# A change to a kernel

A Trainium2 kernel in raw Bass. Each change is traced through the code before it is run; then its result is given, and at the end why.

## The inputs

From the reference program:

~~~python
kernel_name = 'mk_xattn_seq_d2_seqx_r4_f3f353'
~~~

The reference program's inputs, by name, type and shape:

~~~text
x: float32 [8, 100, 512]
ctx_2048: float32 [8, 361, 512]
L0_xattn_w_q: float32 [512, 512]
L0_xattn_w_k: float32 [512, 512]
L0_xattn_w_v: float32 [512, 512]
L0_xattn_w_o: float32 [512, 512]
L0_xattn_alpha: float32 []
L1_xattn_ln1_scale: float32 [512]
L1_xattn_ln1_offset: float32 [512]
L1_xattn_wq1: float32 [512, 2048]
L1_xattn_bq1: float32 [2048]
L1_xattn_wk1: float32 [512, 2048]
L1_xattn_bk1: float32 [2048]
L1_xattn_wv1: float32 [512, 2048]
L1_xattn_bv1: float32 [2048]
L1_xattn_wo1: float32 [2048, 512]
L1_xattn_bo1: float32 [512]
L1_xattn_bias_k1: float32 [1, 1, 16, 128]
L1_xattn_bias_v1: float32 [1, 1, 16, 128]
L1_xattn_ln2_scale: float32 [512]
L1_xattn_ln2_offset: float32 [512]
L1_xattn_wq2: float32 [512, 2048]
L1_xattn_bq2: float32 [2048]
L1_xattn_wk2: float32 [512, 2048]
L1_xattn_bk2: float32 [2048]
L1_xattn_wv2: float32 [512, 2048]
L1_xattn_bv2: float32 [2048]
L1_xattn_wo2: float32 [2048, 512]
L1_xattn_bo2: float32 [512]
L1_xattn_bias_k2: float32 [1, 1, 16, 128]
L1_xattn_bias_v2: float32 [1, 1, 16, 128]
L1_xattn_ln_mlp_scale: float32 [512]
L1_xattn_ln_mlp_offset: float32 [512]
L1_xattn_w_fc1: float32 [512, 2048]
L1_xattn_b_fc1: float32 [2048]
L1_xattn_w_fc2: float32 [2048, 512]
L1_xattn_b_fc2: float32 [512]
~~~

## The kernel

This version passes the check below. Parts that the changes do not touch are left out, as marked.

~~~python
from contextlib import ExitStack
import numpy as np
import concourse.bass as bass
from concourse import mybir
F32 = mybir.dt.float32
F32R = mybir.dt.float32r
ACT = mybir.ActivationFunctionType
ALU = mybir.AluOpType
AX_X = mybir.AxisListType.X
P = 128
B, L, D = 8, 100, 512
S = 361
T = S + 1
H = 16
DC = D // P
HALVES = 2
TURNS = HALVES
NB = B // HALVES
N = NB * L
NQ = N // 2
CH = 121
CHUNKS = [(0, CH), (CH, CH), (2 * CH, T - 2 * CH)]
LAYERS = 2
FB = 16
# ... lines 25 to 35 left out
PT_STEP = BLK + 1
# ... lines 37 to 39 left out
PIECES = {
    "start": "q0 q1 k0 q2 k1 k2",
# ... lines 42 to 56 left out
ORDER = [piece for place in PLACES for piece in pieces(place)]
W_AT = {piece: i for i, piece in enumerate(ORDER)}
OUTPUTS = {"q": 1, "k": DC, "v": 1, "o": DC}
R_AT = {piece: sum(OUTPUTS[kind] for kind, _ in ORDER[:i]) for i, piece in enumerate(ORDER)}
R_LAYER = sum(OUTPUTS[kind] for kind, _ in ORDER)
W_LAYER = len(ORDER)
WBUFS = 4
# ... lines 64 to 85 left out
def made_in_order():
    def products(place):
        return [("y", R_AT[piece] + m) for piece in pieces(place) for m in range(OUTPUTS[piece[0]])]
    def attended(k, b):
        return [("u", U_AT[k, b] + part) for part in range(PARTS[k])]
    order, before = products("start"), []
    for k, b in STEPS:
        order += products((k, b, "a")) + products((k, b, "m")) + before + products((k, b, "b"))
        before = attended(k, b)
# ... lines 95 to 99 left out
def build(nc, xT_d, ctxT_d, ctx_d, l0w_d, alpha_d, head_w_d, cols_d, rows_d, norm_d, mlp_w_d, mlp_b_d, out_d):
    s0_d = nc.dram_tensor("s0_scratch", (H * N,), F32).ap()
    diff_d = nc.dram_tensor("diff_scratch", (LAYERS * H, P), F32).ap()
    dv_d = nc.dram_tensor("dv_scratch", (2, LAYERS * H * P), F32).ap()
    with ExitStack() as ctx:
# ... lines 105 to 119 left out
        mlp_b = sb("mlp_b", [P, FB])
        k_dot = sb("k_dot", [P, LAYERS * H])
        s0_bias = sb("s0_bias", [H, LAYERS])
        w0_hi, w0_lo = split("w0", [P, DC, LAYERS * H])
        s0_cols = sb("s0_cols", [P, len(BLOCKS), NB])
        xT = sb("xT", [P, DC, N])
        h_hi, h_lo = split("h", [P, DC, N])
# ... lines 127 to 133 left out
        with ExitStack() as norm:
            sb("before_norm", [P, DC * RING], F32, norm)
            cen = sb("cen", [P, 2, DC, NQ], F32, norm)
            with ExitStack() as squares:
                sq = sb("sq", [P, 2, DC, NQ], F32, squares)
            y_out = sb("y_out", [P, DC, N], F32, norm)
        with ExitStack() as single:
            q2_hi, q2_lo = split("q2", [P, DC, N], single)
            with ExitStack() as before_batches:
                l0w = [sb(f"l0w{j}", [P, DC, D], F32, before_batches) for j in range(4)]
            with ExitStack() as batches:
                x1 = sb("x1", [P, DC, N], F32, batches)
                x1_hi, x1_lo = split("x1", [P, DC, N], batches)
# ... lines 147 to 151 left out
            with ExitStack() as after_queries:
                x0_out = sb("x0_out", [P, DC, N], F32, after_queries)
# ... lines 154 to 161 left out
        with ExitStack() as mlp:
            x_next = sb("x_next", [P, DC, N], F32, mlp)
            sb("before_norm_too", [P, DC * (RING - N)], F32, mlp)
            sb("norm_space", [P, 2 * 9 * NQ], F32, mlp)
            sb("before_g", [P, 2 * N], F32, mlp)
            g_hi, g_lo = split("g", [P, 2, N], mlp)
            mlp_stage2 = sb("mlp_stage2", [P, 2, D], F32, mlp)
            sb("before_w1", [P, NB * RING - 2 * D], F32, mlp)
            w1_hi, w1_lo = split("w1", [P, 2, D], mlp)
# ... lines 171 to 175 left out
        with ExitStack() as layer_start:
            s0_rows = sb("s0_rows", [H, N], F32, layer_start)
# ... lines 178 to 184 left out
        aside_hi, aside_lo = split("aside", [P, N])
# ... lines 186 to 189 left out
        w_hi, w_lo = zip(*[split(f"wbuf{j}", [P, D]) for j in range(WBUFS)])
        stage = [sb(f"stage{j}", [P, D]) for j in range(STAGES)]
        w0 = sb("w0", [P, DC, LAYERS * H])
        psum = ctx.enter_context(nc.psum_tensor("psum", [P, 8, 512], F32))
        bank = [psum[:, j, :] for j in range(8)]
        S_BANK, PT_BANK, M_BANK = 0, 2, 3
# ... lines 196 to 213 left out
        norm_ld, n_mean, n_cen, n_sq, n_var, n_sd, n_rstd, n_scaled, n_hi, n_lo = sems(
            "norm_ld n_mean n_cen n_sq n_var n_sd n_rstd n_scaled n_hi n_lo")
        stage_ld = [sem(f"stage_ld{j}") for j in range(STAGES)]
        w_hi_s, stage_free = sems("w_hi_s stage_free")
        s0_mm, s0_row, s0_out, s0_ld = sems("s0_mm s0_row s0_out s0_ld")
        dv_hi_s, dv_lo_s, dv_out = sems("dv_hi_s dv_lo_s dv_out")
        dv_ld = [sem(f"dv_ld{j}") for j in range(2)]
        y_mm, y_hi, y_done = sems("y_mm y_hi y_done")
# ... lines 222 to 224 left out
        w1_hi_s, w2_hi_s, w1_ready, w2_ready = sems("w1_hi_s w2_hi_s w1_ready w2_ready")
        g_mm, g_gelu, g_hi_s, g_lo_s, m_mm, m_add = sems("g_mm g_gelu g_hi_s g_lo_s m_mm m_add")
# ... lines 227 to 230 left out
        def chunk(ap, c):
            return ap[:, c * P:(c + 1) * P]
        def attended(turn):
            return ((h_hi, h_lo), (x1_hi, x1_lo))[turn]
        def piece(n):
            return slice(n * NQ, (n + 1) * NQ)
        def batch(b):
            return slice(b * L, (b + 1) * L)
        def slot(h):
            return slice(h % SLOTS * L, (h % SLOTS + 1) * L)
        def columns(ap):
            return ap.rearrange("p (b q) -> p b q", q=L)
        def made_queries(h):
            if h in ASIDE:
                return columns(aside_hi[:, :]), columns(aside_lo[:, :])
            return a_hi[:, DC - 1, :, slot(h)], a_lo[:, DC - 1, :, slot(h)]
        def ring(f, rows):
            return slice(f % RING, f % RING + rows)
        def ring_parts(k):
            f0, f1 = BLOCKS[UNITS[k][0]][0], sum(BLOCKS[UNITS[k][-1]])
            turn = min(f1, (f0 // RING + 1) * RING)
            return [(0, turn - f0, ring(f0, turn - f0))] + [(turn - f0, f1 - f0, ring(turn, f1 - turn))] * (f1 > turn)
        def pt_columns(k, x):
            f0, rows = BLOCKS[UNITS[k][x]]
            start = f0 - BLOCKS[UNITS[k][0]][0]
            return slice(start, start + rows)
        def later_out(j, turn, m):
            n = (0, DC, 2 * DC)[j + turn] + m
            return n, bank[1 + n % 3][:, 0:N]
        def norm_at(half, l):
            return half * (LAYERS + 1) + l
        BETWEEN = norm_at(1, 0)
        def mean_of(j, n):
            return bank[5 + n if j == BETWEEN else n][:, 0:NQ]
        def var_of(j, n):
            return bank[5 + n][:, NQ:N] if j == BETWEEN else bank[2 + n][:, 0:NQ]
        def made_bank(kind, n):
            return bank[M_BANK + (M_AT[kind, n] + 2) % MBUFS]
        def n_pieces(j, n):
            return j * 2 + n + 1
        def n_chunks(j, n, c):
            return (j * 2 + n) * DC + c + 1
        def mlp_out(m):
            return bank[(2, 3, 4, 7)[m]][:, 0:N]
        block = ctx.enter_context(nc.Block())
        @block.sync
        def _(sp):
            def load_ctx_columns(use, b):
                sp.dma_start(c_in[:, :, b * T:(b + 1) * T], ctxT_d[use % TURNS * NB + b]).then_inc(ct_ld[b], 16)
            def load_ctx_rows(use, b):
                rows = ctx_d[use % TURNS * NB + b].rearrange("(t p) d -> p t d", p=CH)
                sp.dma_start(r_in[0:CH, 3 * b:3 * b + 3, :], rows).then_inc(cr_ld[b], 16)
            def load_stage(use, src):
                sp.dma_start(stage[use % STAGES][:, :], src).then_inc(stage_ld[use % STAGES], 16)
            def load_key_weights(i):
                if i < KEYS_BEFORE:
                    wait(sp, kw_sum, i - KEYS + 1)
                    sp.dma_start(kb[i % KEYS][:, :], diff_d[i].partition_broadcast(P)).then_inc(kb_ld[i % KEYS], 16)
                    sp.dma_start(key_stage[i % KEYS][:, :], head_w_d[i * 4 + KINDS.index("q")])\
                      .then_inc(kb_ld[i % KEYS], 16)
                else:
                    sp.wait_ge(kw_sum, i)
                    sp.dma_start(kb_late[:, :], diff_d[i].partition_broadcast(P)).then_inc(late_ld, 16)
                    sp.dma_start(key_stage_late[:, :], head_w_d[i * 4 + KINDS.index("q")]).then_inc(late_ld, 16)
            def load_weights(ph, i):
# ... lines 296 to 341 left out
            def load_bias_rows(ph, pair):
                if pair >= 2:
                    sp.wait_ge(y_mm, ph * R_LAYER + R_AT["v", 2 * pair - 3] + 1)
                elif ph > 0:
                    sp.wait_ge(y_mm, ph * R_LAYER)
# ... lines 347 to 353 left out
            for half in range(HALVES):
                for l in range(LAYERS):
# ... lines 356 to 362 left out
                    sp.dma_start(s0_d.rearrange("(h n) -> h n", n=N), s0_rows[:, :]).then_inc(s0_out, 16)
# ... lines 364 to 366 left out
                    rows1 = s0_d[whole * BLK * NB:H * N].rearrange("(p b) -> p b", b=NB)
# ... lines 368 to 379 left out
                for fb in range(FB):
# ... lines 381 to 384 left out
                    elif fb == 2:
                        sp.wait_ge(y_mm, (ph + 1) * R_LAYER)
                        if half + 1 < HALVES:
                            sp.dma_start(x_next[:, :, :], out_d[1]).then_inc(xn_ld, 16)
                    elif fb >= 4:
                        sp.wait_ge(w2_ready, half * FB + fb - 3)
# ... lines 391 to 396 left out
                for m in range(DC):
                    sp.wait_ge(m_add, half * FB * DC + (DC * (FB - 1) + m + 1))
# ... lines 399 to 401 left out
        def _(pool):
# ... lines 403 to 427 left out
            def split_weights(ph, i):
                use = ph * W_LAYER + i
                held = stage[use % STAGES][:, :]
                hi, lo = w_hi[i % WBUFS][:, :], w_lo[i % WBUFS][:, :]
                pool.wait_ge(stage_ld[use % STAGES], use // STAGES * 16 + 16)
                if i >= WBUFS:
                    user = ORDER[i - WBUFS]
                    pool.wait_ge(y_mm, ph * R_LAYER + R_AT[user] + OUTPUTS[user[0]])
                elif ph > 0:
                    user = ORDER[W_LAYER - WBUFS + i]
                    pool.wait_ge(y_mm, (ph - 1) * R_LAYER + R_AT[user] + OUTPUTS[user[0]])
                copy(hi, held).then_inc(w_hi_s, 1)
                pool.wait_ge(w_hi_s, ph * W_LAYER + i + 1)
                nc.gpsimd.tensor_tensor(lo, held, hi.bitcast(F32), ALU.subtract).then_inc(stage_free, 1)
# ... lines 442 to 446 left out
            for half in range(HALVES):
                for l in range(LAYERS):
                    ph = half * LAYERS + l
                    for i in range(W_LAYER):
                        if norm_at(half, l) == BETWEEN and i == STAGES:
                            pool.wait_ge(n_lo, n_chunks(BETWEEN, 0, DC - 1))
# ... lines 453 to 459 left out
                            nc.gpsimd.memset(pb3[:, :, :].bitcast(F32), 0.0).then_inc(rows_clear, 1)
                        split_weights(ph, i)
                pool.wait_ge(y_mm, ph * R_LAYER + R_AT["v", H - 1] + 1)
                def w1_low(k):
                    pool.wait_ge(w1_hi_s, half * FB + k + 1)
                    nc.gpsimd.tensor_tensor(w1_lo[:, k % 2, :], mlp_stage[k % 4][:, 0, :],
                                            w1_hi[:, k % 2, :].bitcast(F32), ALU.subtract).then_inc(w1_ready, 1)
                def w2_low(k):
                    pool.wait_ge(w2_hi_s, half * FB + k + 1)
                    nc.gpsimd.tensor_tensor(w2_lo[:, k % 2, :], mlp_stage[k % 4][:, 1, :],
                                            w2_hi[:, k % 2, :].bitcast(F32), ALU.subtract).then_inc(w2_ready, 1)
                again = half + 1 < HALVES
                w1_low(0)
                w2_low(0)
                w1_low(1)
                for fb in range(FB):
                    if fb + 2 < FB:
                        w1_low(fb + 2)
                    if fb + 1 < FB:
                        w2_low(fb + 1)
                    if again and fb in CTX_ROWS_AT:
                        ctx_rows_lo(TURNS, CTX_ROWS_AT.index(fb))
        @block.tensor
        def _(pe):
            def mm3(out, a_h, a_l, x_hi, x_lo, start=True, stop=True):
# ... lines 485 to 499 stand in the diff
                return mm
            def key_bias():
                pe.wait_ge(kdot_done, 1)
                pe.wait_ge(lu_copied, TURNS * NB)
                for l in range(LAYERS):
                    mm = pe.matmul(bank[7][0:H, l:l + 1], k_dot[:, l * H:(l + 1) * H], mean_w[:, 0:1])
                mm.then_inc(b0_mm, 1)
            def single_head():
                def weights(j, c):
                    pe.wait_ge(l0w_ld[j * DC + c], 32)
                    for g in range(DC):
                        mm = pe.matmul(bank[j * DC + g], chunk(l0w[2 * j][:, c, :], g), l0w[2 * j + 1][:, c, :],
                                       start=(c == 0), stop=(c == DC - 1))
                        if c == DC - 1:
                            mm.then_inc(lw_mm, 1)
                def queries0():
                    pe.wait_ge(x_lo_s, 1)
                    pe.wait_ge(lw_lo, DC)
                    for m in range(DC):
                        product(bank[m][:, 0:N], lambda c: chunk(qk_hi[:, c, :], m), lambda c: chunk(qk_lo[:, c, :], m),
                                lambda c: h_hi[:, c, :], lambda c: h_lo[:, c, :]).then_inc(lq_mm, 1)
                def queries1(m):
                    n, out = later_out(0, 0, m)
                    pe.wait_ge(x_lo_s, 2)
                    wait(pe, lr_done, n - 2)
                    product(out, lambda c: chunk(qk_hi[:, c, :], m), lambda c: chunk(qk_lo[:, c, :], m),
                            lambda c: x1_hi[:, c, :], lambda c: x1_lo[:, c, :]).then_inc(lr_mm, 1)
                def outputs(turn, m):
# ... lines 528 to 531 left out
                    product(out, lambda c: chunk(vo_hi[:, c, :], m), lambda c: chunk(vo_lo[:, c, :], m),
                            lambda c: u_hi[:, c, :], lambda c: u_lo[:, c, :]).then_inc(lr_mm, 1)
                def scores0(g):
# ... lines 535 to 542 left out
                    product(bank[4 + g % 2][0:L, 0:T], lambda c: q2_hi[:, c, batch(b)], lambda c: q2_lo[:, c, batch(b)],
                            lambda c: c_hi[:, c, ctx_b], lambda c: c_lo[:, c, ctx_b]).then_inc(ls_mm, 1)
                def turn_probs0(g):
# ... lines 546 to 549 left out
                    for t, (t0, rows) in enumerate(CHUNKS):
                        mm = pe.transpose(bank[6][0:rows, t * L:(t + 1) * L], prob0[0:L, g % 2, t0:t0 + rows], ident[0:L, 0:L])
                    mm.then_inc(lp_mm, 1)
                def attend0(g):
# ... lines 554 to 559 left out
                    for t, (_, rows) in enumerate(CHUNKS):
                        mm = mm3(bank[7][0:L, :], p0_hi[0:rows, g % 2, t, :], p0_lo[0:rows, g % 2, t, :],
                                 r_hi[0:rows, 3 * b + t, :], r_lo[0:rows, 3 * b + t, :], start=(t == 0), stop=(t == 2))
                    mm.then_inc(lu_mm, 1)
                def turned(g):
                    pe.wait_ge(lu_copied, g + 1)
                    wait(pe, lu_lo, g)
                    for m in range(DC):
                        mm = pe.transpose(bank[0][:, m * L:(m + 1) * L], chunk(u_rows[0:L, g % 2, :], m), ident[0:L, 0:L])
                    mm.then_inc(lt_mm, 1)
                for c in range(DC):
                    weights(0, c)
                for c in range(DC - 1):
                    weights(1, c)
                queries0()
                weights(1, DC - 1)
# ... lines 576 to 621 left out
            def mean_sums(j, x, added):
                for c in range(DC):
                    added(c)
                    for n in range(2):
                        mm = pe.matmul(mean_of(j, n), mean_w[:, :], x[:, c, piece(n)], start=(c == 0), stop=(c == DC - 1))
                        if c == DC - 1:
                            mm.then_inc(n_mean, 1)
            def keep_busy(count, out=bank[4]):
                for _ in range(count):
                    pe.matmul(out[:, 0:P], mean_w[:, :], mean_w[:, :], start=True, stop=True)
            def square_sums(j):
                if j == BETWEEN:
                    pe.wait_ge(n_cen, n_chunks(j, 1, DC - 1))
                else:
                    keep_busy(BUSY_AT_CENTRE)
                for n in range(2):
                    for c in range(DC):
                        pe.wait_ge(n_sq, n_chunks(j, n, c))
                        mm = pe.matmul(var_of(j, n), mean_w[:, :], sq[:, n, c, :], start=(c == 0), stop=(c == DC - 1))
                    mm.then_inc(n_var, 1)
            def layer(half, l):
                ph = half * LAYERS + l
                j = norm_at(half, l)
                if j != BETWEEN:
                    if ph == 0:
                        mean_sums(j, xT, lambda c: pe.wait_ge(lr_done, 2 * DC + max(c, 1) + 1))
                    else:
                        mean_sums(j, xT, lambda c: pe.wait_ge(y_done, (ph - 1) * R_LAYER + R_AT["o", H - 1] + c + 1))
                    square_sums(j)
                    keep_busy(BUSY_AT_ROOTS)
                def free_bank(kind, n):
                    at = M_AT[kind, n] - MBUFS
                    if at >= 0:
                        user, before = MADE[at]
                        if user == "y":
                            pe.wait_ge(y_done, ph * R_LAYER + before + 1)
                        else:
                            pe.wait_ge(u_lo, ph * U_LAYER + before + 1)
                    return made_bank(kind, n)
                def output(kind, h, m=0):
                    return free_bank("y", R_AT[kind, h] + m)[:, 0:N]
                def weights(kind, h):
# ... lines 664 to 682 stand in the diff
                            lambda c: h_hi[:, c, :], lambda c: h_lo[:, c, :]).then_inc(y_mm, 1)
                def through_keys(h):
                    hi, lo = weights("k", h)
                    pe.wait_ge(y_done, ph * R_LAYER + R_AT["q", h] + 1)
                    q_hi, q_lo = made_queries(h)
                    for m in range(DC):
                        mm3(output("k", h, m), chunk(hi, m), chunk(lo, m), q_hi, q_lo).then_inc(y_mm, 1)
                def values(h):
                    k = UNIT_OF[h]
                    last = ph * U_LAYER + U_AT[k, NB - 1]
                    pe.wait_ge(pb_hi, ph * len(STEPS) + STEPS.index((k, NB - 1)) + 1)
                    pe.wait_ge(pb_lo, ph * len(STEPS) + STEPS.index((k, NB - 1)) + 1)
                    hi, lo = weights("v", h)
                    out = output("v", h)
                    for c in range(DC):
                        if c % (DC // PARTS[k]) == 0:
                            pe.wait_ge(u_lo, last + c * PARTS[k] // DC + 1)
                        mm3(out, chunk(hi, c), chunk(lo, c), a_hi[:, c, :, slot(h)], a_lo[:, c, :, slot(h)],
                            start=(c == 0), stop=False)
                    pe.wait_ge(dv_ld[h // 2 % 2], (ph * (H // 4) + h // 4 + 1) * 48)
                    pe.matmul(out, dv3[:, h // 2 % 2, h % 2 * P:(h % 2 + 1) * P], pb3[:, :, slot(h)], start=False, stop=True)\
                        .then_inc(y_mm, 1)
                def project(h):
                    hi, lo = weights("o", h)
                    pe.wait_ge(y_done, ph * R_LAYER + R_AT["v", h] + 1)
                    for m in range(DC):
                        mm3(output("o", h, m), chunk(hi, m), chunk(lo, m), a_hi[:, 0, :, slot(h)], a_lo[:, 0, :, slot(h)])\
                            .then_inc(y_mm, 1)
# ... lines 711 to 713 left out
                def scores(k, b, x):
# ... lines 715 to 720 left out
                    product(bank[S_BANK + i % 2][0:rows, 0:T], lambda c: a_hi[:, c, b, ring(f0, rows)],
                            lambda c: a_lo[:, c, b, ring(f0, rows)], lambda c: c_hi[:, c, ctx_b],
                            lambda c: c_lo[:, c, ctx_b]).then_inc(s_mm, 1)
                def turn_probs(k, b, x):
                    i = S_AT[k, b, x]
                    rows = BLOCKS[UNITS[k][x]][1]
                    pe.wait_ge(s_norm, ph * S_LAYER + i + 1)
                    turn = ph * S_LAYER + T_AT[k, b, x]
                    if T_AT[k, b, x] == 0:
                        pe.wait_ge(s0_row, ph + 1)
                    wait(pe, pt_lo, turn)
                    for t, (t0, t_rows) in enumerate(CHUNKS):
                        mm = pe.transpose(bank[PT_BANK][0:t_rows, t * PT_STEP:t * PT_STEP + rows],
                                          prob[0:rows, i % 2, t0:t0 + t_rows], ident[0:rows, 0:rows])
                    mm.then_inc(pt_mm, 1)
                def attend(k, b):
                    wide = BLOCKS[UNITS[k][-1]][0] + BLOCKS[UNITS[k][-1]][1] - BLOCKS[UNITS[k][0]][0]
                    pe.wait_ge(pt_lo, ph * S_LAYER + T_AT[k, b, len(UNITS[k]) - 1] + 1)
                    per = DC // PARTS[k]
                    for m in range(DC):
                        part = m // per
                        if m % per == 0:
                            held = free_bank("u", U_AT[k, b] + part)
                        out = held[:, m % per * wide:(m % per + 1) * wide]
                        for t, (_, rows) in enumerate(CHUNKS):
                            mm = mm3(out, chunk(r_hi[0:rows, 3 * b + t, :], m), chunk(r_lo[0:rows, 3 * b + t, :], m),
# ... lines 747 to 756 stand in the diff
                pe.wait_ge(ct_lo_s, (TURNS + 2 * half) * NB)
                pe.wait_ge(cr_lo_s, (TURNS + half) * NB)
                before = None
                for k, b in STEPS:
                    last = None if before is None else (*before, len(UNITS[before[0]]) - 1)
                    if k in LATE and b == 0:
                        scores(k, b, 0)
                        turn_probs(*last)
                        scores(k, b + 1, 0)
                        attend(*before)
                        turn_probs(k, b, 0)
                        run_pieces((k, b, "b"))
                        scores(k, b, 1)
                    elif k in LATE and b == 1:
                        run_pieces((k, b, "a"))
                        scores(k, b, 1)
                        turn_probs(*last)
                        run_pieces((k, b, "m"))
                        attend(*before)
                        turn_probs(k, b, 0)
                        run_pieces((k, b, "b"))
                    else:
                        scores(k, b, 0)
                        if before is not None:
                            turn_probs(*last)
                        run_pieces((k, b, "a"))
                        scores(k, b, 1)
                        if before is not None:
                            attend(*before)
                        turn_probs(k, b, 0)
                        run_pieces((k, b, "b"))
                        if len(UNITS[k]) == 3 and b == 0:
                            turn_probs(k, b, 1)
                            scores(k, b, 2)
                        elif len(UNITS[k]) == 3:
                            scores(k, b, 2)
                            turn_probs(k, b, 1)
                    before = k, b
                run_pieces("last turn")
                turn_probs(*before, len(UNITS[before[0]]) - 1)
                keep_busy(BUSY_AT_LAST_TURN, bank[S_BANK + S_LAYER % 2])
                attend(*before)
                run_pieces("end")
            def mlp_block(half):
                ph = half * LAYERS + LAYERS - 1
                j = norm_at(half, LAYERS)
                again = half + 1 < HALVES
                mean_sums(j, xT, lambda c: pe.wait_ge(y_done, ph * R_LAYER + R_AT["o", H - 1] + c + 1))
                square_sums(j)
                if again:
                    pe.wait_ge(xn_ld, 16)
# ... lines 808 to 828 stand in the diff
                    pe.wait_ge(w2_ready, half * FB + fb + 1)
                    pe.wait_ge(g_lo_s, half * FB + fb + 1)
                    for m in range(DC):
                        if fb > 0:
                            pe.wait_ge(m_add, (half * FB + fb - 1) * DC + m + 1)
                        mm3(mlp_out(m), chunk(w2_hi[:, fb % 2, :], m), chunk(w2_lo[:, fb % 2, :], m),
                            g_hi[:, fb % 2, :], g_lo[:, fb % 2, :]).then_inc(m_mm, 1)
                    if again and fb == SQUARES_AFTER:
                        square_sums(BETWEEN)
            single_head()
            for half in range(HALVES):
                for l in range(LAYERS):
                    layer(half, l)
                mlp_block(half)
        @block.scalar
        def _(act):
            def copy(out, in_):
                return nc.scalar.activation(out, in_, ACT.Copy)
            def ctx_columns_hi(use, b):
                ctx_b = slice(b * T, (b + 1) * T)
                act.wait_ge(ct_ld[b], use * 16 + 16)
                copy(c_hi[:, :, ctx_b], c_in[:, :, ctx_b]).then_inc(ct_hi_s, 1)
            def ctx_rows_hi(use, b):
                at = slice(3 * b, 3 * b + 3)
                act.wait_ge(cr_ld[b], use * 16 + 16)
                copy(r_hi[0:CH, at, :], r_in[0:CH, at, :]).then_inc(cr_hi_s, 1)
            def single_head():
# ... lines 856 to 859 left out
                def weights_hi(j):
                    for g in range(j * DC, j * DC + DC):
                        act.wait_ge(lw_mm, g + 1)
                        copy((qk_hi, vo_hi)[j][:, g % DC, :], bank[g]).then_inc(lw_hi, 1)
                def queries0_hi(m):
                    act.wait_ge(lq_mm, m + 1)
                    copy(q2_hi[:, m, :], bank[m][:, 0:N]).then_inc(lq_hi, 1)
# ... lines 867 to 870 left out
                def exp0(g):
# ... lines 872 to 874 left out
                    nc.scalar.activation(prob0[0:L, g % 2, 1:T], bank[4 + g % 2][0:L, 1:T], ACT.Exp, bias=st[:, 1:2],
                                         scale=FULL_SCALE, accum_out=st[:, 2:3]).then_inc(ls_exp, 1)
                def probs0_hi(g):
                    act.wait_ge(lp_mm, g + 1)
                    wait(act, lu_mm, g - 1)
                    copy(p0_hi[0:CH, g % 2, :, :].rearrange("p t q -> p (t q)"), bank[6][0:CH, 0:3 * L]).then_inc(lp_hi, 1)
                def rows_of(g):
# ... lines 882 to 884 left out
                    nc.scalar.activation(u_rows[0:L, g % 2, :], bank[7][0:L, :], ACT.Copy, scale=stats[0:L, g % 2, 3:4])\
                      .then_inc(lu_copied, 1)
                def turned_hi(g):
                    act.wait_ge(lt_mm, g + 1)
                    copy(attended(g // NB)[0][:, :, batch(g % NB)], bank[0][:, 0:DC * L].rearrange("p (m q) -> p m q", q=L))\
# ... lines 890 to 894 left out
                copy(h_hi[:, :, :], xT[:, :, :]).then_inc(x_hi_s, 1)
# ... lines 896 to 957 left out
            def norm_squares(j, n):
                for c in range(DC):
                    act.wait_ge(n_cen, n_chunks(j, n, c))
                    nc.scalar.activation(sq[:, n, c, :], cen[:, n, c, :], ACT.Square).then_inc(n_sq, 1)
            def norm_roots(j):
                for n in range(2):
                    act.wait_ge(n_var, n_pieces(j, n))
                    nc.scalar.activation(var_of(j, n), var_of(j, n), ACT.Sqrt, bias=eps_col[:, :]).then_inc(n_sd, 1)
            def norm_hi(j):
                for n in range(2):
                    for c in range(DC):
                        act.wait_ge(n_scaled, n_chunks(j, n, c))
                        nc.scalar.activation(h_hi[:, c, piece(n)], cen[:, n, c, :], ACT.Identity,
                                             bias=norm_p[:, j % (LAYERS + 1), c, OFFSET_COL:OFFSET_COL + 1]).then_inc(n_hi, 1)
            def layer(half, l):
                ph = half * LAYERS + l
                if ph == 0:
                    act.wait_ge(b0_mm, 1)
                    nc.scalar.activation(s0_bias[:, :], bank[7][0:H, 0:LAYERS], ACT.Copy, scale=HEAD_SCALE * D)\
                        .then_inc(b0_s, 1)
                if norm_at(half, l) != BETWEEN:
                    load_table(ACT.Sqrt)
                    norm_squares(norm_at(half, l), 0)
                    norm_squares(norm_at(half, l), 1)
                    norm_roots(norm_at(half, l))
# ... lines 983 to 989 stand in the diff
                                         bias=s0_bias[:, l:l + 1], scale=HEAD_SCALE).then_inc(s0_row, 1)
                def made(kind, h, m=0):
                    n = R_AT[kind, h] + m
                    act.wait_ge(y_mm, ph * R_LAYER + n + 1)
                    return columns(made_bank("y", n)[:, 0:N])
                def bias_of(kind, h):
                    return cols[:, kind, l * H + h:l * H + h + 1]
                def queries_hi(h):
                    if ph == 0 and h == ASIDE[0]:
                        act.wait_ge(kw_sum, LAYERS * H)
                    nc.scalar.activation(made_queries(h)[0], made("q", h), ACT.Identity, bias=bias_of(BQ, h))\
                        .then_inc(y_hi, 1)
                def through_keys_hi(h):
                    for m in range(DC):
                        nc.scalar.activation(a_hi[:, m, :, slot(h)], made("k", h, m), ACT.Copy, scale=HEAD_SCALE)\
                            .then_inc(y_hi, 1)
                def values_hi(h):
                    nc.scalar.activation(a_hi[:, 0, :, slot(h)], made("v", h), ACT.Identity, bias=bias_of(BV, h))\
                        .then_inc(y_hi, 1)
                def run_pieces(place, start=0):
                    for kind, h in pieces(place)[start:]:
                        if kind != "o":
                            {"q": queries_hi, "k": through_keys_hi, "v": values_hi}[kind](h)
                def exps(k, b, x):
                    i = S_AT[k, b, x]
# ... lines 1015 to 1021 left out
                    nc.scalar.activation(prob[0:rows, i % 2, :], bank[S_BANK + i % 2][0:rows, 0:T], ACT.Exp,
                                         bias=st[:, 0:1], accum_out=st[:, 2:3]).then_inc(s_exp, 1)
                def probs_hi(k, b, x):
# ... lines 1025 to 1027 left out
                    turned = bank[PT_BANK][0:CH, 0:3 * PT_STEP].rearrange("p (t q) -> p t q", q=PT_STEP)[:, :, 0:rows]
# ... lines 1029 to 1093 left out
            def mlp_block(half):
                def w1_high(k):
                    act.wait_ge(mstage_ld[k % 4], half * (FB // 4 * 16) + k // 4 * 16 + 16)
                    if k >= 2:
                        act.wait_ge(g_mm, half * FB + k - 1)
                    copy(w1_hi[:, k % 2, :], mlp_stage[k % 4][:, 0, :]).then_inc(w1_hi_s, 1)
                def w2_high(k):
                    act.wait_ge(mstage_ld[k % 4], half * (FB // 4 * 16) + k // 4 * 16 + 16)
                    if k >= 2:
                        act.wait_ge(m_mm, (half * FB + k - 1) * DC)
# ... lines 1104 to 1114 left out
                for fb in range(FB):
                    act.wait_ge(g_mm, half * FB + fb + 1)
                    nc.scalar.activation(bank[fb % 2][:, 0:N], bank[fb % 2][:, 0:N], ACT.Gelu, bias=mlp_b[:, fb:fb + 1])\
                      .then_inc(g_gelu, 1)
                    act.wait_ge(g_gelu, half * FB + fb + 1)
                    if fb >= 2:
                        act.wait_ge(m_mm, (half * FB + fb - 1) * DC)
                    copy(g_hi[:, fb % 2, :], bank[fb % 2][:, 0:N]).then_inc(g_hi_s, 1)
                    if fb + 2 < FB:
                        w1_high(fb + 2)
                    if fb + 1 < FB:
# ... lines 1126 to 1130 left out
                    if again and fb in SQUARED_AFTER:
                        norm_squares(BETWEEN, SQUARED_AFTER.index(fb))
                    if again and fb == ROOTS_AFTER:
                        norm_roots(BETWEEN)
                if again:
                    act.wait_ge(g_mm, (half + 1) * FB)
                    norm_hi(BETWEEN)
# ... lines 1138 to 1146 left out
        def _(dve):
            sub = ALU.subtract
            def low(out, value, hi):
                return nc.vector.tensor_tensor(out, value, hi.bitcast(F32), sub)
            def low_biased(out, value, bias, hi):
                return nc.vector.scalar_tensor_tensor(out=out, in0=value, scalar=bias, in1=hi.bitcast(F32), op0=ALU.add,
                                                      op1=sub)
            def low_scaled(out, value, scale, hi):
                return nc.vector.scalar_tensor_tensor(out=out, in0=value, scalar=scale, in1=hi.bitcast(F32), op0=ALU.mult,
# ... lines 1156 to 1160 left out
            def key_sums(i):
# ... lines 1162 to 1167 left out
                for c in range(DC):
                    summed = nc.vector.tensor_tensor_reduce(
                        out=chunk(held, c), in0=chunk(held, c), in1=diffs[:, :], scale=1.0, scalar=0.0, op0=ALU.mult,
# ... lines 1171 to 1176 left out
            def key_parts(l):
                at = slice(l * H, (l + 1) * H)
                dve.wait_ge(kw_sum, (l + 1) * H)
                nc.vector.tensor_copy(w0_hi[:, :, at], w0[:, :, at]).then_inc(w0_hi_s, 1)
                dve.wait_ge(w0_hi_s, l + 1)
                low(w0_lo[:, :, at], w0[:, :, at], w0_hi[:, :, at]).then_inc(w0_s, 1)
            def single_head():
                def weights_lo(j):
                    for g in range(j * DC, j * DC + DC):
                        dve.wait_ge(lw_hi, g + 1)
                        low((qk_lo, vo_lo)[j][:, g % DC, :], bank[g], (qk_hi, vo_hi)[j][:, g % DC, :]).then_inc(lw_lo, 1)
                def queries0_lo(m):
                    dve.wait_ge(lq_hi, m + 1)
                    low(q2_lo[:, m, :], bank[m][:, 0:N], q2_hi[:, m, :]).then_inc(lq_lo, 1)
# ... lines 1191 to 1194 left out
                def maxima0(g):
                    st = stats[0:L, g % 2, :]
                    dve.wait_ge(ls_mm, g + 1)
                    nc.vector.reduce_max(st[:, 0:1], bank[4 + g % 2][0:L, 1:T], AX_X).then_inc(ls_max, 1)
# ... lines 1199 to 1205 left out
                def probs0_lo(g):
                    dve.wait_ge(lp_hi, g + 1)
                    low(p0_lo[0:CH, g % 2, :, :].rearrange("p t q -> p (t q)"), bank[6][0:CH, 0:3 * L],
                        p0_hi[0:CH, g % 2, :, :].rearrange("p t q -> p (t q)")).then_inc(lp_lo, 1)
                def turned_lo(g):
                    u_hi, u_lo = attended(g // NB)
                    dve.wait_ge(lu_hi, g + 1)
                    low(u_lo[:, :, batch(g % NB)], bank[0][:, 0:DC * L].rearrange("p (m q) -> p m q", q=L),
# ... lines 1214 to 1221 left out
                low(h_lo[:, :, :], xT[:, :, :], h_hi[:, :, :]).then_inc(x_lo_s, 1)
# ... lines 1223 to 1295 left out
                    residual(1, m)
            def norm_centre(j, x, n):
                dve.wait_ge(n_mean, n_pieces(j, n))
                for c in range(DC):
                    nc.vector.tensor_tensor(cen[:, n, c, :], x[:, c, piece(n)], mean_of(j, n), sub).then_inc(n_cen, 1)
            def norm_invert(j, n):
                dve.wait_ge(n_sd, n_pieces(j, n))
                nc.vector.reciprocal(var_of(j, n), var_of(j, n)).then_inc(n_rstd, 1)
            def norm_scale(j, n):
                dve.wait_ge(n_rstd, n_pieces(j, n))
                for c in range(DC):
                    scale = norm_p[:, j % (LAYERS + 1), c, SCALE_COL:SCALE_COL + 1]
                    nc.vector.scalar_tensor_tensor(out=cen[:, n, c, :], in0=cen[:, n, c, :], scalar=scale, in1=var_of(j, n),
                                                   op0=ALU.mult, op1=ALU.mult).then_inc(n_scaled, 1)
            def norm_lo(j, n):
                for c in range(DC):
                    dve.wait_ge(n_hi, n_chunks(j, n, c))
                    low_biased(h_lo[:, c, piece(n)], cen[:, n, c, :],
                               norm_p[:, j % (LAYERS + 1), c, OFFSET_COL:OFFSET_COL + 1], h_hi[:, c, piece(n)])\
                        .then_inc(n_lo, 1)
            def norm_dve(j):
                norm_centre(j, xT, 0)
                norm_centre(j, xT, 1)
                if j == 0:
                    key_parts(0)
# ... lines 1321 to 1327 stand in the diff
                    return nc.vector.scalar_tensor_tensor(out=out, in0=value, scalar=bias, in1=x, op0=ALU.add, op1=ALU.add)
                return nc.vector.tensor_tensor(out, value, x, ALU.add)
            def layer(half, l):
                ph = half * LAYERS + l
                if norm_at(half, l) != BETWEEN:
                    norm_dve(norm_at(half, l))
                def made(kind, h, m=0):
                    n = R_AT[kind, h] + m
                    return columns(made_bank("y", n)[:, 0:N])
                def hi_made(kind, h, m=0):
                    at = W_AT[kind, h]
                    dve.wait_ge(y_hi, ph * (R_LAYER - H * DC) + sum(OUTPUTS[x] for x, _ in ORDER[:at] if x != "o") + m + 1)
                def bias_of(kind, h):
                    return cols[:, kind, l * H + h:l * H + h + 1]
                def queries_lo(h):
                    hi_made("q", h)
                    q_hi, q_lo = made_queries(h)
                    low_biased(q_lo, made("q", h), bias_of(BQ, h), q_hi).then_inc(y_done, 1)
                def through_keys_lo(h):
                    for m in range(DC):
                        hi_made("k", h, m)
                        low_scaled(a_lo[:, m, :, slot(h)], made("k", h, m), HEAD_SCALE, a_hi[:, m, :, slot(h)])\
                            .then_inc(y_done, 1)
                def values_lo(h):
                    hi_made("v", h)
                    low_biased(a_lo[:, 0, :, slot(h)], made("v", h), bias_of(BV, h), a_hi[:, 0, :, slot(h)])\
                        .then_inc(y_done, 1)
                def add_output(h):
                    for m in range(DC):
# ... lines 1357 to 1359 left out
                        dve.wait_ge(y_mm, n + 1)
# ... lines 1361 to 1364 left out
                def maxima(k, b, x):
# ... lines 1366 to 1369 left out
                    scored = bank[S_BANK + i % 2][0:rows, 0:T]
# ... lines 1371 to 1382 left out
                def probs_lo(k, b, x):
# ... lines 1384 to 1386 left out
                    turned = bank[PT_BANK][0:CH, 0:3 * PT_STEP].rearrange("p (t q) -> p t q", q=PT_STEP)[:, :, 0:rows]
# ... lines 1388 to 1466 left out
            def mlp_block(half):
# ... lines 1468 to 1474 left out
                def gate_lo(fb):
                    dve.wait_ge(g_hi_s, half * FB + fb + 1)
                    low(g_lo[:, fb % 2, :], bank[fb % 2][:, 0:N], g_hi[:, fb % 2, :]).then_inc(g_lo_s, 1)
                gate_lo(0)
                for fb in range(FB):
                    last = fb == FB - 1
                    if not last:
                        gate_lo(fb + 1)
                    for m in range(DC):
                        dve.wait_ge(m_mm, (half * FB + fb) * DC + m + 1)
# ... lines 1485 to 1487 left out
                    if again and fb in CENTRED_AFTER:
                        norm_centre(BETWEEN, x_next, CENTRED_AFTER.index(fb))
                    if again and fb == INVERTED_AFTER:
                        norm_invert(BETWEEN, 0)
                        norm_invert(BETWEEN, 1)
                    if again and fb == SCALED_AFTER:
                        norm_scale(BETWEEN, 0)
                        norm_scale(BETWEEN, 1)
                    if again and fb == FB - 2:
                        norm_lo(BETWEEN, 0)
                if again:
                    norm_lo(BETWEEN, 1)
                    dve.wait_ge(m_add, FB * DC)
# ... lines 1501 to 1511 left out
def kernel(**inputs):
# ... lines 1513 to 1527 left out
    x = a["x"].reshape(HALVES, N, D)[::-1]
# ... lines 1529 to 1531 left out
    arrays = {
# ... lines 1533 to 1544 left out
        "mlp_w": np.stack([head_cols(a["L1_xattn_w_fc1"]), a["L1_xattn_w_fc2"].reshape(FB, P, D)], 2),
        "mlp_b": a["L1_xattn_b_fc1"].reshape(FB, P).T,
# ... lines 1547 to 1552 left out
    out = nc.dram_tensor("out_dram", (HALVES, P, DC, N), F32, kind="ExternalOutput").ap()
# ... lines 1554 to 1556 left out
~~~

## The check

Each version is built for the chip and then run in the instruction-level simulator with its race detector on. The run must end, and the outputs must be finite and agree with the reference within bounds. A version can fail by a data race, a semaphore race, a deadlock, NaN or inf, wrong values, a read of memory that it has not written, or a refusal by the build. The simulator fills memory that was never written with NaN and refuses most reads of bytes that still belong to an earlier tile.

## Change 1, to the kernel above

~~~diff
--- before.py
+++ after.py
@@ -485,15 +485,19 @@
                 pe.matmul(out, a_h, x_hi, start=start, stop=False)
                 pe.matmul(out, a_h, x_lo, start=False, stop=False)
                 return pe.matmul(out, a_l, x_hi, start=False, stop=stop)
-            def product_of_norm(out, a_h, a_l, j, n):
-                for c in range(DC):
-                    pe.wait_ge(n_hi, n_chunks(j, n, c))
-                    pe.matmul(out, a_h(c), h_hi[:, c, piece(n)], start=(c == 0), stop=False)
-                    pe.matmul(out, a_l(c), h_hi[:, c, piece(n)], start=False, stop=False)
-                for c in range(DC):
-                    pe.wait_ge(n_lo, n_chunks(j, n, c))
-                    mm = pe.matmul(out, a_h(c), h_lo[:, c, piece(n)], start=False, stop=(c == DC - 1))
-                return mm
+            def products_of_norm(j, outs, highs, lows):
+                for n in range(2):
+                    for c in range(DC):
+                        pe.wait_ge(n_hi, n_chunks(j, n, c))
+                        for out, a_h, a_l in zip(outs, highs, lows):
+                            pe.matmul(out[:, piece(n)], a_h(c), h_hi[:, c, piece(n)], start=(c == 0), stop=False)
+                            pe.matmul(out[:, piece(n)], a_l(c), h_hi[:, c, piece(n)], start=False, stop=False)
+                for n in range(2):
+                    for c in range(DC):
+                        pe.wait_ge(n_lo, n_chunks(j, n, c))
+                        ends = [pe.matmul(out[:, piece(n)], a_h(c), h_lo[:, c, piece(n)], start=False, stop=(c == DC - 1))
+                                for out, a_h in zip(outs, highs)]
+                return ends
             def product(out, a_h, a_l, x_hi, x_lo):
                 for c in range(DC):
                     mm = mm3(out, a_h(c), a_l(c), x_hi(c), x_lo(c), start=(c == 0), stop=(c == DC - 1))
@@ -664,19 +668,20 @@
                     i = W_AT[kind, h]
                     pe.wait_ge(stage_free, ph * W_LAYER + i + 1)
                     return w_hi[i % WBUFS], w_lo[i % WBUFS]
-                def bias_scores(n):
+                def first_products():
                     if ph < LAYERS:
                         pe.wait_ge(w0_s, ph + 1)
                     if j == BETWEEN:
                         pe.wait_ge(m_add, (half * FB - 1) * DC + 1)
+                    (q0_hi, q0_lo), (q1_hi, q1_lo) = weights("q", 0), weights("q", 1)
                     first = slice(l * H, (l + 1) * H)
-                    product_of_norm(bank[PT_BANK][0:H, piece(n)], lambda c: w0_hi[:, c, first],
-                                    lambda c: w0_lo[:, c, first], j, n).then_inc(s0_mm, 1)
-                def first_queries(h, n):
-                    hi, lo = weights("q", h)
-                    done = product_of_norm(output("q", h)[:, piece(n)], lambda c: chunk(hi, c), lambda c: chunk(lo, c), j, n)
-                    if n == 1:
-                        done.then_inc(y_mm, 1)
+                    biased, q0, q1 = products_of_norm(
+                        j, (bank[PT_BANK][0:H, 0:N], output("q", 0), output("q", 1)),
+                        (lambda c: w0_hi[:, c, first], lambda c: chunk(q0_hi, c), lambda c: chunk(q1_hi, c)),
+                        (lambda c: w0_lo[:, c, first], lambda c: chunk(q0_lo, c), lambda c: chunk(q1_lo, c)))
+                    biased.then_inc(s0_mm, 1)
+                    q0.then_inc(y_mm, 1)
+                    q1.then_inc(y_mm, 1)
                 def queries(h):
                     hi, lo = weights("q", h)
                     product(output("q", h), lambda c: chunk(hi, c), lambda c: chunk(lo, c),
@@ -747,10 +752,7 @@
                                      pT_hi[0:rows, t, 0:wide], pT_lo[0:rows, t, 0:wide], start=(t == 0), stop=(t == 2))
                         if m % per == per - 1:
                             mm.then_inc(u_mm, 1)
-                for n in range(2):
-                    first_queries(0, n)
-                    bias_scores(n)
-                    first_queries(1, n)
+                first_products()
                 if j == BETWEEN:
                     pe.wait_ge(m_add, half * FB * DC)
                 run_pieces("start", 2)
@@ -808,21 +810,20 @@
                     mean_sums(BETWEEN, x_next, lambda c: None)
                 else:
                     keep_busy(BUSY_AT_ROOTS)
-                def first_hidden(fb, n):
-                    pe.wait_ge(w1_ready, half * FB + fb + 1)
-                    done = product_of_norm(bank[fb % 2][:, piece(n)], lambda c: chunk(w1_hi[:, fb % 2, :], c),
-                                           lambda c: chunk(w1_lo[:, fb % 2, :], c), j, n)
-                    if n == 1:
-                        done.then_inc(g_mm, 1)
+                def first_hidden():
+                    pe.wait_ge(w1_ready, half * FB + 2)
+                    g0, g1 = products_of_norm(
+                        j, (bank[0], bank[1]), (lambda c: chunk(w1_hi[:, 0, :], c), lambda c: chunk(w1_hi[:, 1, :], c)),
+                        (lambda c: chunk(w1_lo[:, 0, :], c), lambda c: chunk(w1_lo[:, 1, :], c)))
+                    g0.then_inc(g_mm, 1)
+                    g1.then_inc(g_mm, 1)
                 def hidden(fb):
                     pe.wait_ge(w1_ready, half * FB + fb + 1)
                     pe.wait_ge(g_lo_s, half * FB + fb - 1)
                     product(bank[fb % 2][:, 0:N], lambda c: chunk(w1_hi[:, fb % 2, :], c),
                             lambda c: chunk(w1_lo[:, fb % 2, :], c), lambda c: h_hi[:, c, :], lambda c: h_lo[:, c, :])\
                         .then_inc(g_mm, 1)
-                for n in range(2):
-                    for fb in range(2):
-                        first_hidden(fb, n)
+                first_hidden()
                 for fb in range(FB):
                     if 0 < fb < FB - 1:
                         hidden(fb + 1)
@@ -983,7 +984,7 @@
                     norm_hi(norm_at(half, l))
                     load_table(ACT.Exp)
                 def bias_row():
-                    act.wait_ge(s0_mm, ph * 2 + 2)
+                    act.wait_ge(s0_mm, ph + 1)
                     act.wait_ge(b0_s, 1)
                     nc.scalar.activation(s0_rows[:, :].rearrange("h (q b) -> h b q", b=NB),
                                          bank[PT_BANK][0:H, 0:N].rearrange("h (b q) -> h b q", q=L), ACT.Identity,
@@ -1321,7 +1322,8 @@
                 for n in range(2):
                     norm_invert(j, n)
                     norm_scale(j, n)
-                    norm_lo(j, n)
+                norm_lo(j, 0)
+                norm_lo(j, 1)
             def add(out, value, x, l, m, first):
                 if first:
                     bias = norm_p[:, l, m, RES_COL:RES_COL + 1]
~~~

### Trace

1. Hunks in order.
- Hunk 1: `product_of_norm` becomes `products_of_norm(j, outs, highs, lows)`. It runs the hi matmuls for n=0 and then n=1 over all outputs, followed by the lo matmuls for n=0 and then n=1. It touches the PSUM outputs, h_hi, h_lo, n_hi and n_lo.
- Hunk 2: `bias_scores` and `first_queries` become `first_products`. Outputs are bank[PT_BANK][0:H, 0:N], output("q",0) and output("q",1); s0_mm gets one increment per phase instead of two, y_mm still two.
- Hunk 3: the call site, previously q0, bias, q1 for each n.
- Hunk 4: `first_hidden` uses bank[0] and bank[1], with one w1_ready wait and two g_mm increments.
- Hunk 5: the ACT wait in `bias_row` changes from `ph * 2 + 2` to `ph + 1`.
- Hunk 6: DVE `norm_lo` moves behind both halves' invert and scale.

2. Counts of s0_mm. Old: two increments per phase, so phase 0 reaches 2 and phase 3 reaches 8, which match ph*2+2. New: one increment per phase gives 1, 2, 3, 4, matching `act.wait_ge(s0_mm, ph + 1)`. The increment sits on the last bias matmul (lo, n=1, c=3). `turn_probs` waits on s0_row, which is unaffected. This closes.

3. Counts of y_mm and g_mm. `zip` returns one matmul per output at the final c, so q0 increments to base+1 and q1 to base+2 in that order. R_AT of q0 and q1 are 0 and 1, since PIECES starts "q0 q1". For the MLP, g0 then g1 gives half*16+1 and +2, and ACT waits fb+1. The w1_ready wait, half*16+2, is met by `w1_low(0)` and `w1_low(1)`, neither of which needs g_mm (the ACT gate starts at k >= 2). This closes.

4. Is there a cycle between DVE, ACT and PE? DVE now issues invert 0, scale 0, invert 1, scale 1, lo 0, lo 1. ACT `norm_hi` waits n_scaled for each chunk, n=0 then n=1. Neither waits on a PE product here; `norm_roots` has both n_var values from `square_sums`, issued earlier. PE waits n_hi up to j*8+8, then n_lo up to j*8+8. For BETWEEN, `norm_lo(BETWEEN, 0)` at fb=14 waits n_hi from ACT after its loop, which needs g_mm 16; PE issues hidden(15) at its fb=14, and gate_lo(15) precedes the DVE wait. Pool waits on n_lo only at i == STAGES, whose value is left out. No cycle is seen in the printed lines.

5. PSUM state of one output across the new loops. NQ=200 and N=400, so piece(0) is columns 0:200 and piece(1) is 200:400 of the same bank. Is each accumulation still intact?
- hi, n=0: c=0 starts with start=True on columns 0:200, and c=1..3 add.
- hi, n=1: c=0 has `start=(c == 0)`, True on columns 200:400 of the same bank and the same quadrants.
- lo, n=0, c=0: start=False on columns 0:200.

The Trainium skill's PSUM page says that a start matmul clears the written bits of the whole 2 KiB bank over the written quadrants, not only of the columns written. So the n=1 start clears the bits of columns 0:200 while that group is still open. The n=0 lo matmul at c=0 then overwrites the eight hi-part matmuls' sum instead of adding. Columns 0:200 end as a_h·h_lo alone, a tiny residue. Previously n=0 had finished, lo part included, before n=1 started, so cleared bits did no harm. The same happens for the bias, q0, q1, g0 and g1. This is a certain numerical fault.

6. Which earlier contents do the new writes meet? The first write after n_hi reaches `n_chunks(j,0,0)` is the bias output, first in `outs`: bank[PT_BANK][0:16, 0:200], with PT_BANK = 2. For j != BETWEEN, `var_of(j, 0)` is `bank[2 + n][:, 0:NQ]` = bank[2][:, 0:200]. These are the same bank and columns, and partitions 0:16 are included.

Who still reads var_of(j,0)? `norm_scale(j, 0)` has `in1=var_of(j, n)` for c = 0, 1, 2, 3, incrementing n_scaled once for each.

Trip at j=0:
- DVE scale c=0 completes, n_scaled = 1.
- ACT `act.wait_ge(n_scaled, 1)` passes and writes h_hi c=0, n_hi = 1.
- PE `pe.wait_ge(n_hi, n_chunks(0, 0, 0))` is a wait for 1 and passes, and PE writes bank 2 columns 0:200.
- DVE scales c=1, 2, 3 for n=0 have nothing that makes PE wait for their reads. n_scaled 2, 3, 4 feed only n_hi 2, 3, 4, which PE waits for after that write.

7. Do other PE waits close it? `w0_s >= 1` comes from `key_parts(0)`, which DVE issues after `norm_centre` and before `norm_invert`, so it gives no order with the scales. `weights("q", 0)` and `weights("q", 1)` wait stage_free from pool, whose chain for i=0 and 1 is stage_ld, y_mm and w_hi_s, none of it tied to n_scaled. `free_bank` for the first two products takes `at < 0` if MBUFS is at least 2 (MBUFS is left out), and it concerns other banks anyway. `keep_busy` only takes time. The m_add wait is for BETWEEN alone.

In the old order first_queries(0, 0) came before bias_scores(0), and it waited n_hi up to chunk (0,3) and n_lo too. That proved all four n=0 scales complete before bank 2 was written. Moving the bias first in an interleaved loop removed that order.

8. Does it also overlap in time? DVE c=1 follows c=0 at once, while ACT needs one activation of 200 columns before PE moves; scales c=2 and c=3 are then still due. The Trainium skill says that a TensorE write and a VectorE read on the same bank and quadrant at once is a PSUM_COLLISION. Here even the bytes overlap, and the later scales would read bias sums instead of reciprocal deviations.

9. Remaining places. Bank 3 holds var_of(j,1), and PE writes it only if a q output maps there, `M_BANK + (M_AT + 2) % MBUFS`; this is not decidable without MBUFS. In the MLP, banks 0 and 1 hold the means, read only by `norm_centre`. Both centre passes precede every scale in DVE's FIFO, and n_centre's reads complete before n_sq and n_var, which `norm_roots` awaits. This closes. For BETWEEN, var lies in banks 5 and 6 and the bias is in bank 2, guarded by `(half * FB - 1) * DC + 1` = 61. The DVE increments counting 61 follow the scales, so this closes too.

10. Weighing. Two faults stand. The unordered PE write of bank 2 against the DVE reads of var_of(0, 0) is met first, already in phase 0's first norm, and no semaphore orders it on any schedule. The cleared written bits follow microseconds later and on a chip would give wrong values at the output. The race detector should report the first one, so a data race on PSUM bank 2 is expected.

Verdict before the run: it fails with a data race (chance of passing: 2 in 100).

### Result

The version failed with a data race.

~~~text
PsumBankConflict: PSUM bank conflict (core 0): PE WRITE(psum) and the earlier DVE READ(psum) both use PSUM bank 2, partitions 0-31, and nothing orders them: the earlier instruction is DVE instruction #260 and engine PE is only synchronized with DVE instructions through #257.
Prior Instruction I-20695 : DVE TensorScalarPtr out=[dt.float32@cen_set+600:[[1600, 128], [1, 200]]] in=[dt.float32@cen_set+600:[[1600, 128], [1, 200]], dt.float32@norm_p_set+9:[[36, 128], [1, 1]], dt.float32@psum_set+1024:[[4096, 128], [1, 200]]] op0=AluOpType.mult reverse0=False op1=AluOpType.mult reverse1=False apply_transpose=False is_tensor_scalar_addr=False is_scalar_tensor_tensor=True is_tensor_tensor_scan=False negate_second_output=False  update:S[n_scaled]++1
Current Instruction I-3006 :  PE Matmult wait:S[n_hi]>=1 out=[dt.float32@psum_set+1024:[[4096, 16], [1, 200]]] in=[dt.float32r@h_hi_set:[[1600, 128], [1, 200]], dt.float32r@w0_hi_set:[[128, 128], [1, 16]]] start_tensor_calc=True stop_tensor_calc=False tile_size=(128, 32) tile_position=(0, 0) 
~~~

## Trying a fix

Step 6 found it: DVE #260 is `norm_scale(0, 0)` at c=3 (`cen_set+600`), and `n_hi>=1` proves only #257, c=0. PE must wait for four `n_scaled` counts before bank 2. Step 5's second start needs mending too: one start and one stop per bank.

~~~diff
--- before.py
+++ after.py
@@ -491,10 +491,11 @@
                         pe.wait_ge(n_hi, n_chunks(j, n, c))
                         for out, a_h, a_l in zip(outs, highs, lows):
-                            pe.matmul(out[:, piece(n)], a_h(c), h_hi[:, c, piece(n)], start=(c == 0), stop=False)
+                            pe.matmul(out[:, piece(n)], a_h(c), h_hi[:, c, piece(n)], start=(n == 0 and c == 0), stop=False)
                             pe.matmul(out[:, piece(n)], a_l(c), h_hi[:, c, piece(n)], start=False, stop=False)
                 for n in range(2):
                     for c in range(DC):
                         pe.wait_ge(n_lo, n_chunks(j, n, c))
-                        ends = [pe.matmul(out[:, piece(n)], a_h(c), h_lo[:, c, piece(n)], start=False, stop=(c == DC - 1))
+                        ends = [pe.matmul(out[:, piece(n)], a_h(c), h_lo[:, c, piece(n)], start=False,
+                                          stop=(n == 1 and c == DC - 1))
                                 for out, a_h in zip(outs, highs)]
                 return ends
@@ -676,4 +677,5 @@
                     (q0_hi, q0_lo), (q1_hi, q1_lo) = weights("q", 0), weights("q", 1)
                     first = slice(l * H, (l + 1) * H)
+                    pe.wait_ge(n_scaled, n_chunks(j, 0, DC - 1))
                     biased, q0, q1 = products_of_norm(
                         j, (bank[PT_BANK][0:H, 0:N], output("q", 0), output("q", 1)),
~~~

The wait for `n_chunks(j, 0, DC - 1)` orders all four reads of bank 2 before the bias. DVE reaches that count without new PE work, so no cycle arises. The n=0 start clears each bank's written bits; the first n=1 matmul then overwrites columns 200:400, and the lo products add to both halves. A left-out user of `s0_mm`, or a simulator check on accumulation groups, is the remaining risk; passing is likely. Chance of passing: 85 in 100.

The patched version passed the check.

The run confirms both edits together; neither was tested alone, and the patched version was not run on a chip. The patch cures the fault and keeps the interleaving. It gives up an overlap: q0 and q1 at c=0 also wait for the four scales, though only bank 2 needs them. "PE must wait for four `n_scaled` counts" is too strict: `n_hi` 4 would do, since each `n_hi` follows its `n_scaled`.

## Why change 1 failed

The deciding rule is that PE and DVE accesses to one PSUM bank and quadrant must be ordered. It is in the message and in the Trainium skill's PSUM page. In the passing kernel, `first_queries(0, 0)` ran first and waited for all four n=0 chunks of `n_hi` and `n_lo`, which follow all four scales. A chip would be harmed if they overlap: PSUM_COLLISION, and here the very bytes being read are overwritten.

The trace in hindsight. The forecast was right, and steps 6 and 7 decided it. The overlap in time that step 8 expects was not shown: the message names the c=3 read as the earlier instruction and says only that nothing orders the two. Step 9 left the q banks open for want of MBUFS, but the passing kernel settles bank 3. There, for every j but BETWEEN, the n=0 products of q0 and q1 waited only for the first half's chunks, with nothing to order them after `norm_scale(j, 1)`, and the detector raised nothing. SCALED_AFTER is left out too, but `norm_lo(BETWEEN, 0)` at fb=14 waits for `n_hi`, which needs the scales, so they precede m_add 61. Step 5's cleared bits were a second real fault by the skill's rule, but the race stopped the run first, so the run did not show it. The patched version does not have it, since it starts only at n=0, c=0. The pass leaves no checker objection to the single s0_mm count or the regrouped `norm_lo` calls.

To carry over. When products are interleaved or reordered, check for each output's first PSUM write which waits the old order had already passed, and which other engine may still read or write that bank and quadrant. Also check that no second `start` lands in a bank and quadrant where an open group still has products to add.
